# A change to a kernel

A Trainium2 kernel in raw Bass. Each change is traced through the code before it is run; then its result is given, and at the end why.

## The inputs

The reference program's inputs, by name, type and shape:

~~~text
x: float32 [8, 256, 256]
ctx_1024: float32 [8, 120, 256]
L0_ffn_w1_w: float32 [1024, 256]
L0_ffn_w1_s: float32 [1024]
L0_ffn_w2_w: float32 [1024, 256]
L0_ffn_w2_s: float32 [1024]
L0_ffn_h1_w: float32 [1024, 1024]
L0_ffn_h1_s: float32 [1024]
L0_ffn_h2_w: float32 [1024, 1024]
L0_ffn_h2_s: float32 [1024]
L0_ffn_w3_w: float32 [256, 1024]
L0_ffn_w3_s: float32 [256]
~~~

## The kernel

This version passes the check below. Parts that the changes do not touch are left out, as marked.

~~~python
import concourse.bass as bass
from concourse import mybir
from contextlib import ExitStack
NB = 8
TB = 256
D = 256
S = 120
F = 1024
NT = 4
TT = 512
NC = 2
EPS = 1e-5
# ... lines 13 to 19 left out
RING = 8
# ... lines 21 to 28 left out
def xattn_ffn(nc, x, ctx_tok, ctx_feat, w12, h1, h2, w3, cols, s3, out):
# ... lines 30 to 34 left out
    with ctx:
        def sb(name, shape, dt, where=ctx):
            return where.enter_context(nc.sbuf_tensor(name, shape, dt))
        def sem(name):
            return ctx.enter_context(nc.semaphore(name))
# ... lines 40 to 51 left out
        early = ExitStack()
        with early:
            gw = {n: sb(f"g_{n}", sh, f32, early) for n, sh in
                  (("w1", [128, 2, F]), ("w2", [128, 2, F]), ("h1", [128, 4, 4, 512]), ("h2", [128, 4, 4, 512]),
                   ("w3", [128, 8, D]))}
            gx = sb("gx", [128, 2, D], f32, early)
            gct = sb("gct", [S, D], f32, early)
            gcf = sb("gcf", [128, 2, S], f32, early)
            gst = sb("gst", [128, 2, 6], f32, early)
            gmv = sb("gmv", [128, 2, 2], f32, early)
            grs = sb("grs", [128, 2], f32, early)
            gxn = sb("gxn", [128, 2, D], f32, early)
            gxt = sb("gxt", [128, 2, TB], f32, early)
            ggl = sb("ggl", [S, TB], f32, early)
            ghh = sb("ghh", [S, TB], f32, early)
            gX = sb("gX", [128, 2, TB], f32, early)
            gSL = sb("gSL", [128, TB], f32, early)
# ... lines 69 to 74 stand in the diff
        TL = sb("TL", [128, RING, TT], f32r)
        WR = [sb(f"WR{i}", [128, 4 * 512], f32r) for i in range(WRING)]
        WB = [sb(f"WB{i}", [128, 4 * 512], bf16) for i in range(WRING)]
        W12 = sb("W12", [128, 2, 2, 2, 512], f32r)
        X = sb("X", [128, 2, 2, 2, TT], f32r)
        SLY = sb("SLY", [128, 4, TT], f32)
        SL, Y = SLY[:, 0:2, :], SLY[:, 2:4, :]
        ct = sb("ct", [128, 2, 2, D], f32)
        cf = sb("cf", [128, 2, 2, 2, S], f32)
        xn = [sb(f"xn{i}", [128, 2, 2, D], f32) for i in range(2)]
        xt = sb("xt", [128, 2, 2, TB], f32)
        gl = sb("gl", [S, 2, TB], f32)
        hh = sb("hh", [S, 2, TB], f32)
        st = sb("st", [128, 2, 4, 2, 9], f32)
        mv = sb("mv", [128, 2, 4, 2, 2], f32)
        rs = sb("rs", [128, 2, 4, 2], f32)
        wS = {n: nc.dram_tensor(f"blocks_{n}", [len(STORED), 128, 4, 512], bf16, kind="Internal").ap() for n in ("h1", "h2")}
        P = [ctx.enter_context(nc.psum_tensor(f"P{i}", [128, 512], f32)) for i in range(8)]
        s_x0 = [sem("s_in0a"), sem("s_in0b")]
        s_x = [sem(f"s_in{b}") for b in range(NB)]
# ... lines 95 to 98 left out
        s_w12 = [sem(f"s_w12{i}") for i in range(2)]
# ... lines 100 to 107 left out
        s_nm, s_keep = sem("s_nm"), [sem("s_keep0"), sem("s_keep1")]
# ... lines 109 to 113 left out
        s_tr = [sem("s_tr1"), sem("s_tr2")]
        s_xt, s_gl, s_X0 = sem("s_xt"), sem("s_gl"), sem("s_X0")
        s_s, s_o = sem("s_s"), sem("s_o")
        e_mv, e_rs, e_xn, e_tr, e_xt, e_s = (sem(f"e_{n}") for n in ("mv", "rs", "xn", "tr", "xt", "s"))
        e_gl, e_h, e_o, e_X0 = (sem(f"e_{n}") for n in ("gl", "h", "o", "X0"))
        s_h, s_x2, s_X1 = sem("s_h"), sem("s_x2"), sem("s_X1")
        s_mm1, s_sl, s_g = sem("s_mm1"), sem("s_sl"), sem("s_g")
        s_td, s_hi, s_lo, s_tf, s_pre = sem("s_td"), sem("s_hi"), sem("s_lo"), sem("s_tf"), sem("s_pre")
        s_p, s_sn, s_cd, s_ge = sem("s_p"), sem("s_sn"), sem("s_cd"), sem("s_ge")
        s_m4, s_y, s_y2, s_out = sem("s_m4"), sem("s_y"), sem("s_y2"), sem("s_out")
        s_ab, s_fl, s_fp, s_ft = sem("s_ab"), sem("s_fl"), sem("s_fp"), sem("s_ft")
        g_w, g_in, g_out = sem("g_w"), sem("g_in"), sem("g_out")
        g_st, g_mv, g_ve, g_rs, g_xn, g_tr = (sem(f"g_{n}") for n in ("st", "mv", "ve", "rs", "xn", "tr"))
        g_xt, g_s, g_gl, g_h, g_o, g_x2 = (sem(f"g_{n}") for n in ("xt", "s", "gl", "h", "o", "x2"))
        g_m, g_sl, g_A, g_B, g_C, g_m3, g_y, g_y2 = (sem(f"g_{n}") for n in ("m", "sl", "A", "B", "C", "m3", "y", "y2"))
        x_v = x.rearrange("(b p j) d -> b p j d", j=2, p=128)
# ... lines 130 to 135 stand in the diff
            return P[(1, 4)[j]][:, 0:D]
        def half_done(eng, j, early, n, late):
            if j == 0:
                eng.wait_ge(early, n)
            else:
                eng.wait_ge(late, 1)
        def gate_no(t, m, p=1):
            return 8 * p + m if t == 0 else 8 + 8 * t + m
        def bank1(t, i, p=1):
            return P[(TURN0 if (t, p) == (0, 0) else TURN[t % 2])[i % 6]]
        def tokens1(t, p):
            return slice(p * TB, (p + 1) * TB) if t == 0 else slice(0, TT)
        LOWER_FIRST = {(0, 2), (0, 4)} | {(1, p) for p in (0, 2, 4, 6)}
        def nth(L, s):
            return ORDER[L].index(s)
# ... lines 151 to 160 left out
        def bank(c, L, s, m):
            if L == 0 and s in (0, 5):
                return P[FIRST[m]]
            return P[SETS[(s + L) % 2][m]]
# ... lines 165 to 171 left out
        def consumed(eng, t, i, p=1):
# ... lines 173 to 199 left out
        SUMS = {1: ((0, 1), (0, 0), (0, 0), 0), 2: ((1, 1), (0, 0), (0, 0), 4), 6: ((1, 0), (0, 0), (0, 0), 8),
# ... lines 201 to 219 left out
        def tested(i):
# ... lines 221 to 228 left out
            return (xn[0], xt)[n][:, :, :, :].rearrange("p a b d -> p (a b d)")
        def reuse_upper(eng, r):
            c, L = max(at for at, n in ENTRIES.items() if n <= r)
# ... lines 232 to 235 left out
        def reuse(eng, r):
            c, L = max(at for at, n in ENTRIES.items() if n <= r)
# ... lines 238 to 243 left out
        def _(eng):
            def load_x(b):
                eng.dma_start(xs[:, 2 * b:2 * b + 2, :], x_v[b]).then_inc(s_x[b], 16)
            def load_cf(t):
                if t >= 2:
                    eng.wait_ge(s_s, 2 * (t - 1))
                eng.dma_start(cf[:, t % 2, :, :, :], ctx_feat[:, t, :, :, :]).then_inc(s_cf[t], 16)
# ... lines 251 to 259 left out
            def load_check(i):
# ... lines 261 to 272 left out
                else:
                    k, blks = divmod((i - 6) % 8, 2)
# ... lines 275 to 278 left out
            eng.dma_start(cf[:, 0, 0, :, :], ctx_feat[:, 0, 0, :, :]).then_inc(e_cf, 16)
            load_x(1)
            eng.dma_start(ct[:, 0, 0, :], ctx_tok[:, 0, :]).then_inc(e_ct, 16)
            eng.dma_start(cf[:, 0, 1, :, :], ctx_feat[:, 0, 1, :, :]).then_inc(s_cf[0], 16)
            eng.dma_start(ct[:, 0, 1, :], ctx_tok[:, 1, :]).then_inc(s_ct[0], 16)
            eng.dma_start(sc[:, :], cols).then_inc(s_sc, 16)
            eng.wait_ge(s_w12[0], 16)
            load_x(2)
            load_x(3)
            eng.wait_ge(s_w12[1], 16)
# ... lines 289 to 319 left out
            with eng.If(v != 0):
                eng.wait_ge(s_out, 16 * (NB + 2))
# ... lines 322 to 326 left out
                for b in range(NB):
# ... lines 328 to 331 left out
                    eng.dma_start(gct[:, :], ctx_tok[0:S, b, :]).then_inc(g_in, 16)
                    eng.wait_ge(g_y2, b + 1)
                    eng.dma_start(out_v[b], gx[:, :, :]).then_inc(g_out, 16)
                eng.wait_ge(g_out, 16 * NB)
            eng.wait_ge(s_out, 16 * (NB + 2))
        @block.gpsimd
        def _(eng):
# ... lines 339 to 352 left out
            def load_w12(i):
                eng.dma_start(W12[:, i, :, :, :], w12[:, i, :, :, :]).then_inc(s_w12[i], 16)
# ... lines 355 to 381 left out
                if r >= WRING:
                    reuse_upper(eng, r - WRING)
                for p in range(4):
                    if PAIRS[p][0] == L:
                        eng.wait_ge(s_S[p], 16)
                eng.dma_start(upper_place(r), wS[("h1", "h2")[L]][STORED[s]].rearrange("p k o -> p (k o)")).then_inc(s_wb[r % WRING], 16)
                if r >= WRING:
                    reuse(eng, r - WRING)
                eng.dma_start(place(r), wS[("h1", "h2")[L]][STORED[s]].rearrange("p k o -> p (k o)")).then_inc(s_w[r % WRING], 16)
            rstd_half(0, 0)
            rstd_half(0, 1)
            load_w12(0)
            rstd(0, 1)
            eng.wait_ge(s_rs[0], 2)
            eng.wait_ge(s_nm, 1)
# ... lines 397 to 405 stand in the diff
            load_upper_block(MADE, h1, BLOCK[5])
            load_block(0, h1, BLOCK[0])
            load_raw(0)
            rstd(0, 3)
            load_raw(1)
            load_raw(2)
            load_raw(3)
            rstd(1, 2)
            rstd(1, 3)
            for p in range(1, 5):
                load_sum(0, 0, p)
            load_w(0, 0, 6)
            load_w(0, 1, 0)
            for p in range(1, 5):
                load_sum(0, 1, p)
# ... lines 421 to 446 left out
            with eng.If(v != 0):
                for b in range(NB):
# ... lines 449 to 453 left out
                        eng.tensor_tensor(grs[:, :], grs[:, :], mhalf[:, :], ALU.pow).then_inc(g_rs, 1)
        @block.scalar
        def _(eng):
            def magnitude(i):
                eng.wait_ge(s_chk[i % 4], 16 * (i // 4 + 1))
                eng.activation(tested(i), tested(i), ACT.Abs).then_inc(s_ab, 1)
            def table(func):
                eng.activation(spare[:, :], mhalf[:, :], func)
            def copy_t(b):
                eng.wait_ge(s_tr[0], b + 1)
                if b >= 2:
                    eng.wait_ge(s_s, b - 1)
                eng.activation(xt[:, b % 2, :, :], side(b)[:, :].rearrange("p (c t) -> p c t", c=2),
                               ACT.Copy).then_inc(s_xt, 1)
            def act_s(b):
# ... lines 469 to 475 stand in the diff
                if t >= 2 and b % 2 == 0:
                    eng.wait_ge(s_mm1, 16 * t)
                eng.activation(X[:, t % 2, 0, :, (b % 2) * TB:(b % 2 + 1) * TB],
                               side(b)[:, :].rearrange("p (c t) -> p c t", c=2), ACT.Copy).then_inc(s_X0, 1)
            def copy_half(j):
                half_done(eng, j, e_tr, 1, s_tr[0])
                eng.activation(xt[:, 0, :, j * 128:(j + 1) * 128], piece(j)[:, 0:TB].rearrange("p (c t) -> p c t", c=2),
                               ACT.Copy).then_inc(e_xt if j == 0 else s_xt, 1)
            def act_half(j):
                half_done(eng, j, e_s, 1, s_s)
                eng.activation(gl[:, 0, j * 128:(j + 1) * 128], piece(j)[0:S, 0:128],
                               ACT.Gelu_apprx_tanh).then_inc(e_gl if j == 0 else s_gl, 1)
# ... lines 488 to 493 stand in the diff
                               ACT.Copy).then_inc(s_X0, 1)
            def silu(t, m, p=1):
                g = gate_no(t, m, p)
                eng.wait_ge(s_mm1, 2 * g + 1)
                if g >= 2:
                    eng.wait_ge(s_g, g - 1)
                if (t, m) == (2, 0):
                    eng.wait_ge(s_fl, 9)
                at = tokens1(t, p)
                eng.activation(SL[:, g % 2, at], bank1(t, 2 * m, p)[:, at], ACT.Silu, scale=sc[:, m:m + 1]).then_inc(s_sl, 1)
            def hi(c, L, s, kk):
                f = fill(c, L, s, kk)
                if s in PLAIN:
                    source_ready(eng, c, L, 4 * PLAIN[s][0] + kk, PLAIN[s][1])
                else:
# ... lines 509 to 512 left out
                eng.activation(TH[:, f % RING, :], operand(c, L, s, kk), ACT.Copy).then_inc(s_hi, 1)
            def hi4(c, half, k):
# ... lines 515 to 518 left out
                eng.activation(TH[:, f % RING, :], target(c, 1)[:, k, half, :], ACT.Copy, scale=SMALL).then_inc(s_hi, 1)
            def make_rounded(half):
                eng.wait_ge(s_wb[MADE], 16)
                at = slice(half * 1024, (half + 1) * 1024)
                eng.activation(WR[MADE][:, at], WB[MADE][:, at], ACT.Copy).then_inc(s_conv, 1)
            def snap(c, L, s, m):
# ... lines 525 to 528 left out
                eng.activation(tile(target(c, L), to, m), bank(c, L, s, m)[:, :], ACT.Copy).then_inc(s_sn, 1)
            def put_back(c, m):
                consumed_last(eng, 2 * c + 1, SETS[0][m])
                eng.activation(bank(c, 0, 2, m)[:, :], tile(target(c, 0), (1, 0), m), ACT.Copy).then_inc(s_pre, 1)
# ... lines 533 to 610 left out
            def layer1(t):
                for m in range(8 if t == 0 else 0):
# ... lines 613 to 615 left out
                    if m == 6:
                        copy_t(2)
                for m in range(8):
                    silu(t, m)
                    if t == 0 and m == 5:
                        copy_t(3)
                    if t == 2 and m in (3, 4):
                        copy_t(3 + m)
                    if t % 2 == 0 and m % 2 == 1:
                        hi(t // 2, 0, 0, m // 2)
                    if t % 2 == 1 and 3 <= m <= 6:
                        hi(t // 2, 0, 1, m - 3)
                    if (t, m) in BESIDE1:
                        magnitude(BESIDE1[t, m])
            table(ACT.Gelu_apprx_tanh)
            copy_half(0)
# ... lines 632 to 641 stand in the diff
            layer1(0)
            early_products(0)
            layer1(1)
            late_products(0)
            for c in range(NC):
                square(c)
                gelu(c, 1, (1, 0), 0)
                gelu(c, 1, (1, 0), 1)
                for i in range(4):
                    hi4(c, 1, 4 + i)
                    if i >= 2:
                        if c == 0:
                            copy_t(2 + i)
                        else:
                            gelu(c, 1, (1, 0), i)
                if c == 0:
                    gelu(0, 1, (1, 0), 2)
                    gelu(0, 1, (1, 0), 3)
                    act_s(4)
                    act_s(5)
                for k in range(8):
                    hi4(c, 0, k)
                if c == 0:
                    first(4)
                    first(5)
                    layer1(2)
                    early_products(1)
                    layer1(3)
                    late_products(1)
# ... lines 671 to 677 stand in the diff
                    eng.activation(ggl[:, :], P[1][0:S, 0:TB], ACT.Gelu_apprx_tanh).then_inc(g_gl, 1)
                    eng.wait_ge(g_tr, 2 * b + 2)
                    eng.activation(gX[:, :, :], P[0][:, :].rearrange("p (c t) -> p c t", c=2), ACT.Copy).then_inc(g_xt, 1)
                    for m in range(8):
                        eng.wait_ge(g_m, 24 * b + m + 1)
                        eng.activation(gSL[:, :], P[3][:, 0:TB], ACT.Silu, scale=sc[:, m:m + 1]).then_inc(g_sl, 1)
                    for n, (dst, done) in enumerate(((gB, g_B), (gA, g_C))):
                        for m in range(8):
                            eng.wait_ge(g_m, 24 * b + 8 + 8 * n + m + 1)
                            col = 16 + 8 * n + m
                            eng.activation(dst[:, m, :], P[3][:, 0:TB], ACT.Gelu, scale=sc[:, col:col + 1]).then_inc(done, 1)
        @block.vector
        def _(eng):
            def stats(norm, b):
                spread(norm, b)
                gather(norm, b)
# ... lines 694 to 703 left out
            def scale(norm, b):
                if b >= 2:
                    eng.wait_ge(s_tr[norm], b - 1)
                eng.wait_ge(s_mv[norm], b + 1)
                eng.wait_ge(s_rs[norm], b + 1)
                for j in range(2):
                    eng.tensor_scalar(xn[norm][:, b % 2, j, :], xs[:, 2 * b + j, :], mv[:, norm, b % 4, j, 0:1],
                                      rs[:, norm, b % 4, j:j + 1], ALU.subtract, ALU.mult).then_inc(s_xn[norm], 1)
# ... lines 712 to 722 left out
            def scale_half(norm, j):
                half_done(eng, j, e_mv, norm + 1, s_mv[norm])
                half_done(eng, j, e_rs, norm + 1, s_rs[norm])
                eng.tensor_scalar(xn[norm][:, 0, j, :], carried(j) if norm else xs[:, j, :], mv[:, norm, 0, j, 0:1], rs[:, norm, 0, j:j + 1],
                                  ALU.subtract, ALU.mult).then_inc(s_xn[norm], 1)
            def gate_half(j):
                half_done(eng, j, e_gl, 1, s_gl)
                at = slice(j * 128, (j + 1) * 128)
                eng.tensor_tensor(hh[:, 0, at], piece(j)[0:S, 0:128], gl[:, 0, at],
                                  ALU.mult).then_inc(e_h if j == 0 else s_h, 1)
            def first_half_0():
                eng.wait_ge(e_tr, 2)
                eng.tensor_copy(X[:, 0, 0, :, 0:128], piece(0)[:, 0:TB].rearrange("p (c t) -> p c t", c=2)).then_inc(e_X0, 1)
            def second_half(j):
                half_done(eng, j, e_X0, 1, s_X0)
                at = slice(j * 128, (j + 1) * 128)
                last = eng.tensor_tensor(X[:, 0, 1, :, at], piece(j)[:, 0:TB].rearrange("p (c t) -> p c t", c=2),
                                         X[:, 0, 0, :, at].bitcast(f32), ALU.subtract)
                if j == 1:
                    last.then_inc(s_X1, 1)
            def gate(b):
# ... lines 744 to 750 stand in the diff
            def add_in(b):
                eng.wait_ge(s_o, b + 1)
                r = xs[:, 2 * b:2 * b + 2, :]
                eng.tensor_tensor(r, side(b)[:, :].rearrange("p (j d) -> p j d", j=2), r, ALU.add).then_inc(s_x2, 1)
                eng.wait_ge(s_x2, b)
            def second(b):
                t = b // 2
                eng.wait_ge(s_X0, b + 1)
                at = slice((b % 2) * TB, (b % 2 + 1) * TB)
                eng.tensor_tensor(X[:, t % 2, 1, :, at], side(b)[:, :].rearrange("p (c t) -> p c t", c=2),
                                  X[:, t % 2, 0, :, at].bitcast(f32), ALU.subtract).then_inc(s_X1, 1)
            def both(t, m, p=1):
                g = gate_no(t, m, p)
                eng.wait_ge(s_mm1, 2 * g + 2)
                eng.wait_ge(s_sl, g + 1)
                if t == 1 and m % 4 == 0:
                    raw_left(eng, m // 4)
                at = tokens1(t, p)
                eng.scalar_tensor_tensor(out=source(t // 2, 0)[:, m, t % 2, at], in0=bank1(t, 2 * m + 1, p)[:, at],
                                         scalar=sc[:, 8 + m:9 + m], in1=SL[:, g % 2, at],
                                         op0=ALU.mult, op1=ALU.mult).then_inc(s_g, 1)
            def add(c, L, s, kk):
                one, two, to, at = SUMS[s]
# ... lines 774 to 795 left out
            def lo4(c, half, k):
# ... lines 797 to 799 left out
                eng.scalar_tensor_tensor(out=TL[:, f % RING, :], in0=target(c, 1)[:, k, half, :], scalar=SMALL,
                                         in1=TH[:, f % RING, :], op0=ALU.mult, op1=ALU.subtract).then_inc(s_lo, 1)
            def guard():
                eng.tensor_tensor(mag[:, 0:8], sc[:, 0:8], sc[:, 8:16], ALU.mult).then_inc(s_q, 1)
                eng.scalar_tensor_tensor(out=mag[:, 8:24], in0=sc[:, 16:32], scalar=-1.0, in1=sc[:, 16:32],
                                         op0=ALU.mult, op1=ALU.max).then_inc(s_qa, 1)
                eng.wait_ge(s_q, 1)
                eng.scalar_tensor_tensor(out=mag[:, 0:8], in0=mag[:, 0:8], scalar=-1.0, in1=mag[:, 0:8],
                                         op0=ALU.mult, op1=ALU.max).then_inc(s_qa, 1)
                eng.wait_ge(s_qa, 2)
                eng.tensor_reduce(most[:, :], mag[:, :].rearrange("p (v m) -> p v m", v=3), AX.X, ALU.max).then_inc(s_most, 1)
                eng.wait_ge(s_most, 1)
                for at, (low, high) in ((slice(0, 1), (2.0 ** -20, 2.0 ** -8)), (slice(1, 3), (2.0 ** -12, 0.06))):
                    n = TESTS + 2 * at.start
                    eng.tensor_scalar(fl[:, n:n + at.stop - at.start], most[:, at], high, None, ALU.is_gt).then_inc(s_gd, 1)
                    n = n + at.stop - at.start
                    eng.tensor_scalar(fl[:, n:n + at.stop - at.start], most[:, at], low, None, ALU.is_lt).then_inc(s_gd, 1)
# ... lines 817 to 837 left out
            def square(c):
                for s in range(NP):
                    if (c, s) == (1, 0):
                        guard()
                    if c == 0 and s in (2, 3):
                        stats(0, 2 + s)
# ... lines 844 to 862 left out
                    if c == 0 and s == 4:
                        stats(0, 6)
                    if c == 0 and s == 5:
                        scale(0, 5)
                    if s == 6:
# ... lines 868 to 874 left out
                        if c == 0:
                            stats(0, 7)
# ... lines 877 to 926 left out
            def last(c, half, q):
                t = 2 * c + half
                n = 4 * c + 2 * (1 - half) + q
                p = P[SETS[0][2 * (1 - half) + q]]
# ... lines 931 to 937 left out
                    eng.wait_ge(s_tf, fill4(c, half, 7) + 1)
                y = Y[:, q, :].rearrange("p (j d) -> p j d", j=2)
                eng.scalar_tensor_tensor(out=y, in0=p[:, :].rearrange("p (j d) -> p j d", j=2), scalar=1.0 / SMALL,
                                         in1=s3b[:, :].rearrange("p (j d) -> p j d", j=1).broadcast_to([128, 2, D]),
                                         op0=ALU.mult, op1=ALU.mult).then_inc(s_y, 1)
                eng.wait_ge(s_y, n + 1)
                r = xs[:, 4 * t + 2 * q:4 * t + 2 * q + 2, :]
                eng.tensor_tensor(r, y, r, ALU.add).then_inc(s_y2, 1)
            def final(j):
                eng.wait_ge(s_m4, 3 + j + 1)
                at = slice((j % 2) * D, (j % 2 + 1) * D)
                eng.scalar_tensor_tensor(out=Y[:, j // 2, at], in0=P[(SETS[0] + SETS[1])[2 + j]][:, 0:D], scalar=1.0 / SMALL,
                                         in1=s3b[:, :], op0=ALU.mult, op1=ALU.mult).then_inc(s_y, 1)
                eng.wait_ge(s_y, 6 + j + 1)
                eng.tensor_tensor(xs[:, 8 + j, :], Y[:, j // 2, at], xs[:, 8 + j, :], ALU.add).then_inc(s_y2, 1)
# ... lines 953 to 962 stand in the diff
                    if m == 7:
                        stats(0, 3)
                for m in range(8):
                    both(t, m)
                    if t == 0 and m == 1:
                        scale(0, 3)
                    if t == 2 and m < 2:
                        scale(0, 6 + m)
                    if t % 2 == 1 and 2 <= m <= 5:
                        add(t // 2, 0, 1, m - 2)
                    if t % 2 == 1 and m >= 4:
                        lo(t // 2, 0, 1, m - 4)
                    if t % 2 == 0 and m in (3, 5, 7):
                        lo(t // 2, 0, 0, m // 2 - 1)
                    if (t, m) in BESIDE1:
# ... lines 978 to 991 left out
            eng.tensor_scalar(nm[:, :], mv[:, 0, 1, :, 0], -1.0, None, ALU.mult).then_inc(s_nm, 1)
# ... lines 993 to 1005 left out
            stats(1, 1)
# ... lines 1007 to 1011 left out
            for c in range(NC):
# ... lines 1013 to 1029 left out
                    last(c, 1, 0)
                    last(c, 1, 1)
                if c == 0:
                    last(c, 0, 0)
                    last(c, 0, 1)
                    layer1(2)
                    early_products(1)
                    layer1(3)
                    late_products(1)
                else:
                    last(c, 1, 0)
                    last(c, 1, 1)
                    eng.wait_ge(s_fp, 1)
                    eng.tensor_reduce(ft[0:1, 0:1], P[SETS[1][3]][0:1, 0:TESTS + GUARDS], AX.X, ALU.max).then_inc(s_ft, 1)
                    for j in range(4):
                        final(j)
# ... lines 1046 to 1052 stand in the diff
                        if norm:
                            eng.wait_ge(g_o, b + 1)
                            eng.tensor_tensor(gx[:, :, :], P[2][:, :].rearrange("p (j d) -> p j d", j=2), gx[:, :, :], ALU.add).then_inc(g_x2, 1)
                            eng.wait_ge(g_x2, b + 1)
# ... lines 1057 to 1062 stand in the diff
                        eng.wait_ge(g_mv, n + 1)
                        eng.wait_ge(g_rs, n + 1)
                        for j in range(2):
                            eng.tensor_scalar(gxn[:, j, :], gx[:, j, :], gmv[:, j, 0:1], grs[:, j:j + 1],
                                              ALU.subtract, ALU.mult).then_inc(g_xn, 1)
                        if norm == 0:
                            eng.wait_ge(g_gl, b + 1)
                            eng.tensor_tensor(ghh[:, :], P[1][0:S, 0:TB], ggl[:, :], ALU.mult).then_inc(g_h, 1)
                    for m in range(8):
                        eng.wait_ge(g_sl, 8 * b + m + 1)
                        eng.scalar_tensor_tensor(out=gA[:, m, :], in0=P[4][:, 0:TB], scalar=sc[:, 8 + m:9 + m], in1=gSL[:, :],
                                                 op0=ALU.mult, op1=ALU.mult).then_inc(g_A, 1)
                    eng.wait_ge(g_m3, b + 1)
                    for j in range(2):
                        eng.tensor_tensor(gy[:, j, :], P[5][:, j * D:(j + 1) * D], s3b[:, :], ALU.mult).then_inc(g_y, 1)
                    eng.wait_ge(g_y, 2 * b + 2)
                    eng.tensor_tensor(gx[:, :, :], gy[:, :, :], gx[:, :, :], ALU.add).then_inc(g_y2, 1)
        @block.tensor
        def _(eng):
            def turn(norm, b):
                if norm == 0 and b >= 2:
                    eng.wait_ge(s_X1, b - 1)
                if norm == 0 and b in (4, 5):
                    gelu_done(eng, 0, 1, b, 0)
                for j in range(2):
                    if (norm, b) == (0, 1):
                        eng.wait_ge(e_xn, j + 1)
                    else:
                        eng.wait_ge(s_xn[norm], 2 * b + j + (-1 if norm == 0 else 1))
                    for c in range(2):
                        out_ = eng.transpose(side(b)[:, c * TB + j * 128:c * TB + (j + 1) * 128],
                                             xn[norm][:, b % 2, j, c * 128:(c + 1) * 128], ident[:, :])
# ... lines 1095 to 1103 stand in the diff
                eng.wait_ge(s_ct[b // 2], 16)
                eng.wait_ge(s_h, b + 1)
                for j in range(2):
                    out_ = eng.matmul(side(b)[:, j * D:(j + 1) * D], hh[:, b % 2, j * 128:(j + 1) * 128],
                                      ct[0:S, (b // 2) % 2, b % 2, :], start=True, stop=True)
                out_.then_inc(s_o, 1)
            def first_free(t, i, p=1):
                c = t // 2
                if i >= 6:
                    consumed(eng, t, i - 6, p)
                elif (t, p) == (0, 1):
                    consumed(eng, 0, 10 + i, 0)
                elif t % 2 == 1:
                    if i < 2:
                        consumed(eng, t - 1, 14 + i)
                    else:
                        gelu_done(eng, c, 0, i - 2, 0)
                elif t == 2:
                    if i < 2:
                        gelu_done(eng, 0, 1, 6 + i, 0)
                    else:
                        eng.wait_ge(s_y, i - 1)
            def group(t, i, p=1):
                m, v = divmod(i, 2)
                at = tokens1(t, p)
                for k in range(2):
                    for h in range(2):
# ... lines 1131 to 1144 stand in the diff
                    if s == 0:
                        consumed_last(eng, 2 * c, FIRST[m])
                    if s == 5:
                        kept(eng, c, 0, 0, m)
                    if s == 1:
                        if m >= 2:
                            consumed_last(eng, 2 * c + 1, SETS[1][m])
                        else:
                            eng.wait_ge(s_X1, 4 * c + 3 + m)
                    if s == 2:
                        eng.wait_ge(s_pre, 4 * c + m + 1)
                    if s == 3:
                        kept(eng, c, 0, 1, m)
                    if s == 4:
                        kept(eng, c, 0, 2, m)
# ... lines 1160 to 1172 left out
            def product(c, L, s):
                r = entry(c, L, s)
                lower_first = (L, s) in LOWER_FIRST
                def upper(kk, m):
                    at = kk * 512 + m * 128
                    return eng.matmul(bank(c, L, s, m)[:, :], WB[r % WRING][:, at:at + 128], TH[:, fill(c, L, s, kk) % RING, :],
                                      start=(not lower_first and s in FRESH[L] and kk == 0),
                                      stop=(lower_first and kk == 3), skip_group_check=True)
                def lower(kk, m):
                    at = kk * 512 + m * 128
                    return eng.matmul(bank(c, L, s, m)[:, :], WR[r % WRING][:, at:at + 128], TL[:, fill(c, L, s, kk) % RING, :],
# ... lines 1184 to 1192 left out
                if (L, s) in ((0, 5), (0, 6)):
                    for m in range(4):
                        for kk in range(4):
# ... lines 1196 to 1199 left out
                            out_ = one(kk, m)
                            if m == 3:
                                out_.then_inc(used[0], 1)
                else:
                    for kk in range(4):
                        eng.wait_ge(ready[0], fill(c, L, s, kk) + 1)
                        for m in (2, 3, 0, 1) if (L, s, kk) == (0, 1, 0) else range(4):
                            if kk == 0:
                                bank_free(c, L, s, m)
                            out_ = one(kk, m)
                        out_.then_inc(used[0], 1)
                if (L, s) == (0, 0):
                    weigh(4 * c + 2)
                    weigh(4 * c + 3)
# ... lines 1214 to 1220 left out
                for m in range(4):
                    for kk in range(4):
                        if m == 0:
                            eng.wait_ge(ready[1], fill(c, L, s, kk) + 1)
                        out_ = two(kk, m)
                        if m == 3:
                            out_.then_inc(used[1], 1)
                        elif kk == 3:
                            out_.then_inc(s_p, 1)
            def out_bank(c, half, j):
                if (c, half) == (1, 0):
                    return P[(SETS[0] + SETS[1])[2 + j]][:, 0:D]
                return P[SETS[0][2 * (1 - half) + j // 2]][:, (j % 2) * D:(j % 2 + 1) * D]
            def layer4_upper(c, half, k, js=range(4)):
# ... lines 1235 to 1239 left out
                for j in js:
# ... lines 1241 to 1246 left out
                    out_ = eng.matmul(out_bank(c, half, j), TH[:, f % RING, j * 128:(j + 1) * 128],
                                      WB[r % WRING][:, k * D:(k + 1) * D], start=(k == 0 and (own or j % 2 == 0)),
                                      stop=False, skip_group_check=True)
                    if j == 3:
                        out_.then_inc(s_th, 1)
            def layer4_lower(c, half, k, js=range(4)):
# ... lines 1253 to 1257 left out
                for j in js:
                    out_ = eng.matmul(out_bank(c, half, j), TL[:, f % RING, j * 128:(j + 1) * 128],
                                      WR[r % WRING][:, k * D:(k + 1) * D], start=False, stop=(k == 7), skip_group_check=True)
                    if k == 7 and (j == 1 or (c, half) == (1, 0)):
                        out_.then_inc(s_m4, 1)
                    elif j == 3:
                        out_.then_inc(s_tf, 1)
            def spin(n):
                for _ in range(n):
                    eng.matmul(P[0][:, 0:256], pad[:, 0:128], pad[:, :], start=True, stop=True)
# ... lines 1268 to 1274 left out
                if t == 2 and i in (6, 8):
                    turn(0, 3 + i // 2)
                if t == 2 and i in (12, 14):
                    score(i // 2)
            def attend4(half, k, upper):
                if (half, k, upper) == (1, 3, True):
                    turn(0, 4)
                    turn(0, 5)
                if (half, k, upper) == (1, 3, False):
                    score(4)
                    score(5)
                if (half, k, upper) == (1, 6, False):
                    weigh(4)
                    weigh(5)
                if (half, k, upper) == (0, 7, True):
                    turn(1, 4)
# ... lines 1291 to 1311 stand in the diff
                            turn(0, 2)
                eng.wait_ge(s_X1, 2 * t + 2)
                for i in range(16):
                    first_free(t, i)
                    group(t, i).then_inc(s_mm1, 1)
                    attend(t, i)
            def carry_half(j):
                eng.wait_ge(s_x0[j], 16)
                eng.matmul(carried(j), ident[:, :], xs[:, j, :], start=True, stop=False)
            def turn_half(norm, j):
                eng.wait_ge(s_xn[norm], j + 1)
                for c in range(2):
                    out_ = eng.transpose(piece(j)[:, c * 128:(c + 1) * 128], xn[norm][:, 0, j, c * 128:(c + 1) * 128], ident[:, :])
                out_.then_inc(e_tr if j == 0 else s_tr[norm], 1)
            def score_half(j):
                eng.wait_ge(e_cf, 16)
                half_done(eng, j, e_xt, 1, s_xt)
                for c in range(2):
                    out_ = eng.matmul(piece(j)[0:S, 0:128], cf[:, 0, 0, c, :], xt[:, 0, c, j * 128:(j + 1) * 128],
                                      start=(c == 0), stop=(c == 1))
                out_.then_inc(e_s if j == 0 else s_s, 1)
            def weigh_half(j):
                eng.wait_ge(e_ct, 16)
                half_done(eng, j, e_h, 1, s_h)
                eng.matmul(carried(j), hh[:, 0, j * 128:(j + 1) * 128], ct[0:S, 0, 0, :],
                           start=False, stop=True).then_inc(e_o if j == 0 else s_o, 1)
            eng.wait_ge(s_pad, 1)
            spin(SPIN[0])
            eng.wait_ge(s_id, 2)
            carry_half(0)
            spin(SPIN[1])
            turn_half(0, 0)
            turn_half(0, 1)
            score_half(0)
            score_half(1)
            carry_half(1)
            weigh_half(0)
            weigh_half(1)
            turn(0, 1)
# ... lines 1351 to 1356 stand in the diff
                product(c, 0, 5)
                layer1(2 * c + 1)
                for s in ORDER[0][2:]:
                    product(c, 0, s)
                for s in ORDER[1]:
                    product(c, 1, s)
                for half in (1, 0):
                    if (c, half) == (1, 0):
                        for k in range(4):
                            layer4_upper(c, half, k)
                        for k in range(4):
                            layer4_lower(c, half, k)
                        gelu_done(eng, 1, 1, 7, 0)
                        eng.wait_ge(s_fl, TESTS)
                        eng.wait_ge(s_gd, 4)
                        eng.matmul(P[SETS[1][3]][0:1, 0:TESTS + GUARDS], ones[:, :], fl[:, :], start=True, stop=True).then_inc(s_fp, 1)
# ... lines 1373 to 1389 left out
            with eng.If(v != 0):
                eng.wait_ge(g_w, 16 * 7)
                for b in range(NB):
                    def turned(norm):
                        for j in range(2):
                            eng.wait_ge(g_xn, 4 * b + 2 * norm + j + 1)
                            for c in range(2):
                                out_ = eng.transpose(P[0][:, c * TB + j * 128:c * TB + (j + 1) * 128],
                                                     gxn[:, j, c * 128:(c + 1) * 128], ident[:, :])
                        out_.then_inc(g_tr, 1)
                    turned(0)
                    eng.wait_ge(g_xt, 2 * b + 1)
                    for c in range(2):
                        out_ = eng.matmul(P[1][0:S, 0:TB], gcf[:, c, :], gxt[:, c, :], start=(c == 0), stop=(c == 1))
                    out_.then_inc(g_s, 1)
                    eng.wait_ge(g_h, b + 1)
                    for j in range(2):
                        out_ = eng.matmul(P[2][:, j * D:(j + 1) * D], ghh[:, j * 128:(j + 1) * 128], gct[:, :], start=True, stop=True)
                    out_.then_inc(g_o, 1)
                    turned(1)
                    eng.wait_ge(g_xt, 2 * b + 2)
                    for m in range(8):
                        if m:
                            eng.wait_ge(g_A, 8 * b + m)
                        for v_, n in enumerate(("w1", "w2")):
                            for k in range(2):
                                out_ = eng.matmul(P[3 + v_][:, 0:TB], gw[n][:, k, m * 128:(m + 1) * 128], gX[:, k, :],
                                                  start=(k == 0), stop=(k == 1))
                        out_.then_inc(g_m, 1)
                    for i, (n, src, ready, done) in enumerate((("h1", gA, g_A, g_B), ("h2", gB, g_B, g_C))):
                        eng.wait_ge(ready, 8 * (b + 1))
                        for m in range(8):
                            if m:
                                eng.wait_ge(done, 8 * b + m)
                            for k in range(8):
                                blk = k // 4 + 2 * (m // 4)
                                out_ = eng.matmul(P[3][:, 0:TB], gw[n][:, k % 4, blk, (m % 4) * 128:(m % 4 + 1) * 128], src[:, k, :],
                                                  start=(k == 0), stop=(k == 7))
                            out_.then_inc(g_m, 1)
                    eng.wait_ge(g_C, 8 * (b + 1))
                    for j in range(2):
                        for k in range(8):
                            out_ = eng.matmul(P[5][:, j * D:(j + 1) * D], gA[:, k, j * 128:(j + 1) * 128], gw["w3"][:, k, :],
                                              start=(k == 0), stop=(k == 7))
                    out_.then_inc(g_m3, 1)
_INS = ["x", "ctx_tok", "ctx_feat", "w12", "h1", "h2", "w3", "cols", "s3"]
def kernel(x, ctx_1024, L0_ffn_w1_w, L0_ffn_w1_s, L0_ffn_w2_w, L0_ffn_w2_s, L0_ffn_h1_w, L0_ffn_h1_s,
# ... lines 1437 to 1447 left out
    arrays = {
        "x": np.asarray(x).reshape(NB * TB, D),
        "ctx_tok": np.pad(c.transpose(1, 0, 2), ((0, 128 - S), (0, 0), (0, 0))),
        "ctx_feat": c.reshape(NT, 2, S, 2, 128).transpose(4, 0, 1, 3, 2),
# ... lines 1452 to 1464 left out
    args.append(nc.dram_tensor("out", (NB * TB, D), mybir.dt.float32, kind="ExternalOutput").ap())
    xattn_ffn(nc, *args)
    r = run_bass_kernel_spmd(nc, [given], core_ids=[0])
    return r.results[0]["out"].reshape(NB, TB, D)
~~~

## The check

Each version is built for the chip and then run in the instruction-level simulator with its race detector on. The run must end, and the outputs must be finite and agree with the reference within bounds. A version can fail by a data race, a semaphore race, a deadlock, NaN or inf, wrong values, a read of memory that it has not written, or a refusal by the build. The simulator fills memory that was never written with NaN and refuses most reads of bytes that still belong to an earlier tile.

## Change 1, to the kernel above

~~~diff
--- before.py
+++ after.py
@@ -69,6 +69,7 @@
             gA = sb("gA", [128, 8, TB], f32, early)
             gB = sb("gB", [128, 8, TB], f32, early)
             gy = sb("gy", [128, 2, D], f32, early)
+            gz = sb("gz", [128, 1], f32, early)
         xs = sb("xs", [128, 16, D], f32)
         H = [sb("H0", [128, 8, 2, TT], f32), sb("H1", [128, 8, 2, TT], f32)]
         TH = sb("TH", [128, RING, TT], f16)
@@ -130,6 +131,8 @@
         out_v = out.rearrange("(b p j) d -> b p j d", j=2, p=128)
         def side(b):
             return P[2 + b % 2]
+        def scored(b):
+            return (P[0] if b == 1 else side(b))[0:S, 0:TB]
         def piece(j):
             return P[(2, 5)[j]]
         def carried(j):
@@ -397,9 +400,9 @@
             for j in range(2):
                 eng.tensor_scalar(xn[0][:, 1, j, :], xs[:, 2 + j, :], nm[:, j:j + 1], rs[:, 0, 1, j:j + 1],
                                   ALU.add, ALU.mult).then_inc(e_xn, 1)
-            load_w12(1)
             rstd_half(1, 0)
             rstd_half(1, 1)
+            load_w12(1)
             rstd(1, 1)
             load_upper_block(0, h1, BLOCK[0])
             rstd(0, 2)
@@ -469,7 +472,7 @@
                 eng.wait_ge(s_s, b + 1)
                 if b >= 2:
                     eng.wait_ge(s_h, b - 1)
-                eng.activation(gl[:, b % 2, :], side(b)[0:S, 0:TB], ACT.Gelu_apprx_tanh).then_inc(s_gl, 1)
+                eng.activation(gl[:, b % 2, :], scored(b), ACT.Gelu_apprx_tanh).then_inc(s_gl, 1)
             def first(b):
                 t = b // 2
                 eng.wait_ge(s_tr[1], b + 1)
@@ -488,6 +491,10 @@
             def keep_half(j):
                 eng.wait_ge(s_xn[1], j + 1)
                 eng.activation(xs[:, j, :], carried(j), ACT.Copy).then_inc(s_keep[j], 1)
+            def copy_t_by_chunk():
+                eng.wait_ge(s_tr[0], 2)
+                for c in range(2):
+                    eng.activation(xt[:, 1, c, :], side(1)[:, c * TB:(c + 1) * TB], ACT.Copy).then_inc((e_xt, s_xt)[c], 1)
             def first_half_1():
                 eng.wait_ge(s_tr[1], 1)
                 eng.activation(X[:, 0, 0, :, 128:256], piece(1)[:, 0:TB].rearrange("p (c t) -> p c t", c=2),
@@ -632,10 +639,10 @@
             copy_half(1)
             act_half(0)
             act_half(1)
-            copy_t(1)
+            copy_t_by_chunk()
+            keep_half(0)
             act_s(1)
             first_half_1()
-            keep_half(0)
             keep_half(1)
             table(ACT.Silu)
             eng.wait_ge(s_sc, 16)
@@ -671,7 +678,7 @@
             eng.wait_ge(s_ft, 1)
             v = eng.value_load(ft[0:1, 0:1].bitcast(i32))
             with eng.If(v != 0):
-                for b in range(NB):
+                with eng.Fori(0, NB) as b:
                     eng.wait_ge(g_tr, 2 * b + 1)
                     eng.activation(gxt[:, :, :], P[0][:, :].rearrange("p (c t) -> p c t", c=2), ACT.Copy).then_inc(g_xt, 1)
                     eng.wait_ge(g_s, b + 1)
@@ -744,7 +751,7 @@
                 eng.wait_ge(s_gl, b + 1)
                 if b >= 2:
                     eng.wait_ge(s_o, b - 1)
-                eng.tensor_tensor(hh[:, b % 2, :], side(b)[0:S, 0:TB], gl[:, b % 2, :], ALU.mult).then_inc(s_h, 1)
+                eng.tensor_tensor(hh[:, b % 2, :], scored(b), gl[:, b % 2, :], ALU.mult).then_inc(s_h, 1)
             def resid(b):
                 add_in(b)
                 stats(1, b)
@@ -953,10 +960,11 @@
             def layer1(t):
                 for m in range(8 if t == 0 else 0):
                     both(0, m, 0)
+                    if m == 0:
+                        stats(0, 2)
                     if m == 1:
                         scale(1, 1)
-                        stats(0, 2)
-                    if m == 3:
+                    if m == 2:
                         scale(0, 2)
                     if m == 4:
                         second(1)
@@ -1046,7 +1054,7 @@
             eng.wait_ge(s_ft, 1)
             v = eng.value_load(ft[0:1, 0:1].bitcast(i32))
             with eng.If(v != 0):
-                for b in range(NB):
+                with eng.Fori(0, NB) as b:
                     eng.wait_ge(g_in, 48 * (b + 1))
                     for norm in range(2):
                         n = 2 * b + norm
@@ -1057,6 +1065,7 @@
                         for j in range(2):
                             eng.bn_stats(gst[:, j, :], gx[:, j, :]).then_inc(g_st, 1)
                         eng.wait_ge(g_st, 2 * n + 2)
+                        eng.memset(gz[:, :], 0.0)
                         for j in range(2):
                             agg = eng.bn_aggr(gmv[:, j, :], gst[:, j, :])
                         agg.then_inc(g_mv, 1)
@@ -1095,9 +1104,12 @@
                 out_.then_inc(s_tr[norm], 1)
             def score(b):
                 eng.wait_ge(s_cf[b // 2], 16)
-                eng.wait_ge(s_xt, b + 1)
+                if b != 1:
+                    eng.wait_ge(s_xt, b + 1)
                 for c in range(2):
-                    out_ = eng.matmul(side(b)[0:S, 0:TB], cf[:, (b // 2) % 2, b % 2, c, :], xt[:, b % 2, c, :],
+                    if b == 1:
+                        eng.wait_ge(*((e_xt, 2), (s_xt, 2))[c])
+                    out_ = eng.matmul(scored(b), cf[:, (b // 2) % 2, b % 2, c, :], xt[:, b % 2, c, :],
                                       start=(c == 0), stop=(c == 1))
                 out_.then_inc(s_s, 1)
             def weigh(b):
@@ -1131,14 +1143,6 @@
                         w = W12[:, m // 4, v, k, (m % 4) * 128:(m % 4 + 1) * 128]
                         out_ = eng.matmul(bank1(t, i, p)[:, at], w, X[:, t % 2, h, k, at],
                                           start=(k == 0 and h == 0), stop=(k == 1 and h == 1))
-                return out_
-            def half_group(i, h):
-                m, v = divmod(i, 2)
-                at = tokens1(0, 0)
-                for k in range(2):
-                    w = W12[:, m // 4, v, k, (m % 4) * 128:(m % 4 + 1) * 128]
-                    out_ = eng.matmul(bank1(0, i, 0)[:, at], w, X[:, 0, h, k, at],
-                                      start=(h == 0 and k == 0), stop=(h == 1 and k == 1))
                 return out_
             def bank_free(c, L, s, m):
                 if L == 0:
@@ -1291,21 +1295,15 @@
                     turn(1, 5)
             def layer1(t):
                 if t == 0:
-                    eng.wait_ge(s_w12[0], 16)
-                    eng.wait_ge(e_X0, 1)
-                    eng.wait_ge(s_X0, 1)
-                    for i in range(2):
-                        half_group(i, 0)
-                    weigh(1)
                     eng.wait_ge(s_X1, 1)
                     for i in range(16):
-                        if i == 8:
-                            eng.wait_ge(s_w12[1], 16)
+                        if i % 8 == 0:
+                            eng.wait_ge(s_w12[i // 8], 16)
+                        if i in (3, 4):
+                            eng.wait_ge(s_keep[i - 3], 1)
                         if i >= 6:
                             consumed(eng, 0, i - 6, 0)
-                        if i in (3, 4):
-                            eng.wait_ge(s_keep[i - 3], 1)
-                        (half_group(i, 1) if i < 2 else group(0, i, 0)).then_inc(s_mm1, 1)
+                        group(0, i, 0).then_inc(s_mm1, 1)
                         if i == 9:
                             turn(1, 1)
                         if i == 12:
@@ -1351,6 +1349,7 @@
             score(1)
             turn_half(1, 0)
             turn_half(1, 1)
+            weigh(1)
             for c in range(NC):
                 layer1(2 * c)
                 product(c, 0, 0)
~~~

### Trace

1. Hunks in order.
- `gz` [128,1] f32 joins the `early` stack.
- `scored(b)` gives `P[0][0:S, 0:TB]` for b=1, else `side(b)`.
- Gpsimd: `load_w12(1)` goes behind `rstd_half(1, 0)` and `rstd_half(1, 1)`.
- `act_s` and `gate` read `scored(b)`.
- `copy_t_by_chunk` copies P3 to `xt[:, 1]` in two pieces, incrementing `e_xt`, then `s_xt`.
- Scalar: `keep_half(0)` goes before `act_s(1)`.
- Scalar and vector fallback loops become `eng.Fori(0, NB)`.
- Vector `layer1(0)`: `stats(0, 2)` to m=0, `scale(0, 2)` to m=2.
- Vector fallback: a memset of `gz` before `bn_aggr`.
- Tensor: `score(1)` waits per chunk and writes P0. `half_group` is gone. `layer1(0)` drops the `e_X0`/`s_X0` waits. `weigh(1)` goes before `layer1(0)`.

2. `gz` costs 4 bytes plus padding, and the early stack is closed before the lasting tensors from `xs` on are allocated. The early tensors add to about 118 KiB. The lasting ones from `xs` on already hold 16+64+8+16 KiB before the `WR` buffers, so `gz` overlays a later buffer and should not raise the peak. Could its memset hit live data? Vector first waits `g_in >= 48*(b+1)`. The sync fallback loads start behind `eng.wait_ge(s_out, 16 * (NB + 2))`, and those stores follow `s_y2` and the last matmuls. Nothing reads `gz`, so no unwritten byte is read either.

3. Is P0 free when `score(1)` writes it? Before it, the printed tensor code writes P0 only in `spin`, on the same engine, whose matmuls run in order. Nobody reads the spin result. `score(1)` has `start=(c == 0)`, so old written-bits do not matter. The output [120,256] is 1 KiB in one bank.

4. Who writes P0 next? Gate groups use `bank1(0, i, 0)`, a table left out. The fallback also uses P0, much later. Tensor runs `score(1)`, `turn_half(1,0)`, `turn_half(1,1)`, `weigh(1)`, then `layer1(0)`. `weigh(1)` has `eng.wait_ge(s_h, b + 1)`, value 2. That is `gate(1)` complete, and gate waited `s_gl >= 2`, which is `act_s(1)` complete. Both P0 readers are finished before any group, whichever index has P0. The turn halves write P2 and P5, so they do not collide with those reads.

5. P3: `turn(0, 1)` writes it, and the chunk copies read it after `s_tr[0] >= 2` (1 from `turn_half(0,1)`, 2 from `turn(0,1)`). The next writer is `weigh(1)`. Its `s_h >= 2` leads back through `s_gl` and `s_s >= 2` to the second score matmul and its `s_xt >= 2`, hence both copies. During the first score matmul scalar may still read P3, but tensor writes P0. This is where keeping the old bank would have collided; the new bank avoids it.

6. Semaphore counts. `e_xt`: `copy_half(0)` gives 1, chunk 0 gives 2. `s_xt`: `copy_half(1)` gives 1, chunk 1 gives 2, `copy_t(2)` gives 3. `score_half(0)` needs `e_xt >= 1`, `score_half(1)` needs `s_xt >= 1`. Can another increment meet these? All are made by scalar in FIFO order, so each threshold belongs to one instruction. The matmul for c=0 waits (e_xt,2) and reads `xt[:,1,0,:]`; c=1 waits (s_xt,2) and reads `xt[:,1,1,:]`. Copy shapes are [128,256] on both sides. For b=2, `s_xt >= 3` agrees with the former totals.

7. Removed waits in tensor `layer1(0)`. Group 0 reads `X[:, 0, 0 and 1, :, 0:256]`. Only `s_X1 >= 1` remains, incremented by `second_half(1)`. That one waited `s_X0 >= 1`, covering scalar's 128:256 half. `second_half(0)` waits `e_X0 >= 1` before it and writes earlier in vector's FIFO. The condition therefore rests on vector's order, with the two halves called in index order in unseen lines. The combined group starts at (k,h)=(0,0) and stops at (1,1), so the accumulation is whole. `return out_` survives below `group`. No printed call of `half_group` remains.

8. Trips: i=0 waits `s_w12[0]`; i=3 and 4 wait `s_keep[0]`, `s_keep[1]`; i=6 begins `consumed`; i=8 waits `s_w12[1]`; i=15 is plain. The P1/P4 guards stand at the same indices. The last P5 reader is `second_half(1)`, complete at `s_X1 >= 1`.

9. Can the earlier `weigh(1)` deadlock? Formerly it preceded `s_X1 >= 1` and every `s_mm1` increment, so `gate(1)` could depend only on earlier tensor work: the turn halves, also ahead now. The removed half groups ahead of `weigh(1)` signalled nothing. `ct[:,0,1]` is covered by `s_ct[0] >= 16`. `s_o` goes 1, 2 as `add_in(1)` expects.

10. Can `keep_half(0)` before `act_s(1)` deadlock? It waits `s_xn[1] >= 1`, made by `scale_half(1, 0)` on vector. If vector ran `gate(1)` ahead of it, there would be a ring: gate waits `s_gl` 2, behind the keep. Vector lines 993 to 1005 are left out, so the order cannot be read. The other inputs of that scale are first-stage products: `e_o`, statistics, and `rstd_half(1, 0)`, which now comes even before `load_w12(1)`. `weigh(1)` standing after both turn halves fits a late gate, though that is no proof. The keep itself reads P1 after the scale has read it, while vector's next half is in P4.

11. Gpsimd order: the rstd halves do not need W12, and `load_w12(1)` has no wait of its own in the printed body. Sync waits `s_w12[1]` only after `load_x(2)` and `load_x(3)`, so stats(0,2) has input. The tensor needs it at i=8. No ring appears.

12. Vector `layer1(0)`: order of stats calls stays (1,1), (0,2), (0,3), so counts inside `spread`/`gather` keep their sequence. `scale(0, 2)` at m=2 waits `s_mv[0] >= 3` and `s_rs[0] >= 3`, from `stats(0,2)` at m=0 and `rstd(0,2)`. Ahead of that rstd stand `rstd(1,1)`, fed by `stats(1,1)` before layer1, and `load_upper_block(0, ...)`, body unseen. `xn[0]` slot 0 is protected by `s_tr[0] >= 1`. `scale(1,1)` increments `s_xn[1]` and `stats(0, 2)` does not, so their swap mixes no counts.

13. Fallback loops: with register b, scalar waits go 1, 7, 15 for `g_tr >= 2*b+1` at b=0, 3, 7; `g_m >= 24*b+m+1` ends at first-stage 176. The Python partners increment to the same totals. Printed bodies use b only in wait values; `n = 2 * b + norm` feeds waits, and `if norm` is still a Python value. No tensor slice uses b there. Whether the builder accepts `Fori` and such waits inside the `If` is unsettled; the Trainium skill does not say.

14. The memset stands after `g_st >= 2*n+2` and before the two `bn_aggr`. It writes legal SBUF, and vector is FIFO, so both aggregates still start after the wait. Repeated writes of `gz` come from one engine, separated by many waited instructions, e.g. `g_mv >= n+1`, so they cannot overlap. `gmv` and `gst` keep their ordering.

15. Weighing: no printed line yields a fault. Remaining risks are the hidden vector order of step 10 (a hang) and the loop form of step 13 (a refusal). The riskiest new access is the P0 score of batch 1 against the first gate groups; `eng.wait_ge(s_h, b + 1)` in `weigh(1)` closes it. The forecast is a pass.

Verdict before the run: it passes the check (chance of passing: 79 in 100).

### Result

The version passed the check. It also gave the right result on a Trainium2 chip.

## Why change 1 passed

A near version failed with a data race:

~~~text
PsumBankConflict: PSUM bank conflict (core 0): PE WRITE(P3) and the earlier Activation READ(P3) both use PSUM bank 3, partitions 0-31, and nothing orders them: the earlier instruction is Activation instruction #7 and engine PE is only synchronized with Activation instructions through #6.
Prior Instruction I-504 : ACT Activation out=[dt.float32@xt_set+768:[[1024, 128], [1, 256]]] in=[dt.float32@P3_set+256:[[512, 128], [1, 256]], 0, 1, 0] func=ActivationFunctionType.Copy  update:S[s_xt]++1
[cut]
~~~

From that version to this one:

~~~diff
--- before.py
+++ after.py
@@ -132,4 +132,6 @@
         def side(b):
             return P[2 + b % 2]
+        def scored(b):
+            return (P[0] if b == 1 else side(b))[0:S, 0:TB]
         def piece(j):
             return P[(2, 5)[j]]
@@ -471,5 +473,5 @@
                 if b >= 2:
                     eng.wait_ge(s_h, b - 1)
-                eng.activation(gl[:, b % 2, :], side(b)[0:S, 0:TB], ACT.Gelu_apprx_tanh).then_inc(s_gl, 1)
+                eng.activation(gl[:, b % 2, :], scored(b), ACT.Gelu_apprx_tanh).then_inc(s_gl, 1)
             def first(b):
                 t = b // 2
@@ -750,5 +752,5 @@
                 if b >= 2:
                     eng.wait_ge(s_o, b - 1)
-                eng.tensor_tensor(hh[:, b % 2, :], side(b)[0:S, 0:TB], gl[:, b % 2, :], ALU.mult).then_inc(s_h, 1)
+                eng.tensor_tensor(hh[:, b % 2, :], scored(b), gl[:, b % 2, :], ALU.mult).then_inc(s_h, 1)
             def resid(b):
                 add_in(b)
@@ -1108,5 +1110,5 @@
                     if b == 1:
                         eng.wait_ge(*((e_xt, 2), (s_xt, 2))[c])
-                    out_ = eng.matmul(side(b)[0:S, 0:TB], cf[:, (b // 2) % 2, b % 2, c, :], xt[:, b % 2, c, :],
+                    out_ = eng.matmul(scored(b), cf[:, (b // 2) % 2, b % 2, c, :], xt[:, b % 2, c, :],
                                       start=(c == 0), stop=(c == 1))
                 out_.then_inc(s_s, 1)
~~~

The risky point is the score of batch 1 starting before the second chunk copy has finished. In `score(1)` the first matmul waits, of the two chunk copies, only for `(e_xt, 2)`, the first chunk. Scalar may then still be reading `side(1)[:, c * TB:(c + 1) * TB]` for c=1, that is bank P3.

The near version wrote that matmul to `side(b)[0:S, 0:TB]`, also P3. Its message names the pair: PE WRITE(P3) against Activation READ(P3), instruction I-504, with input `P3_set+256` and update `s_xt`. That is the second chunk copy. PE was synchronized only through the Activation instruction before it. The columns differ (0 to 255 written, 256 to 511 read), but the PSUM page's rule is bank × 32-partition quadrant, not address, and the message applies the same.

Here `return (P[0] if b == 1 else side(b))[0:S, 0:TB]` moves the output to P0, and `act_s` and `gate` read it through the same name. P3 is next written by `weigh(1)`, whose `eng.wait_ge(s_h, b + 1)` follows gate, gelu, the score and `(s_xt, 2)`. That same wait retires both readers of P0 before the gate groups start. In the kernel before the change, one `eng.wait_ge(s_xt, b + 1)` stood before both score matmuls and followed the whole copy.

The trace in hindsight. The forecast was right. Step 5 decided it: it named the overlap of the first score matmul with the second chunk copy and said the old bank would have collided, which the near version's message confirms. Steps 3 and 4 close the new bank P0.

One figure is off: the printed early tensors add to about 119 KiB per partition, not the 118 of step 2, and nothing rests on it. Step 4 holds whatever the left-out bank tables say, because `s_h >= 2` retires both P0 readers first.

Steps 7, 10 and 12 rested on left-out vector or gpsimd lines. The pass settles step 10's ring (none occurs) and step 13's doubt about building `Fori` inside the `If`. Whether the fallback branch was executed is not shown, so its loop counts and the `gz` memset remain checked by reading only.

To carry over. When one copy out of a PSUM bank is split so that a matmul can start after the first piece, check that the matmul's output lies in another bank, or in other 32-partition quadrants, than the second piece still reads; disjoint columns do not help.
